# A change to a kernel

A Trainium2 kernel in raw Bass. Each change is traced through the code before it is run; then its result is given, and at the end why.

## The inputs

From the reference program:

~~~python
kernel_name = 'mk_recurrent_d2_jaxref_r8_7e8f4d'
~~~

The reference program's inputs, by name, type and shape:

~~~text
L0_attn_hs: float32 [4, 1024, 128]
L0_attn_ln1_g: float32 [128]
L0_attn_ln1_b: float32 [128]
L0_attn_ln2_g: float32 [128]
L0_attn_ln2_b: float32 [128]
L0_attn_ca_sub_w: float32 [2, 384, 128]
L0_attn_ca_Wl_w: float32 [1, 2]
L0_attn_ca_W_w: float32 [384, 128]
L0_attn_ca_B_w: float32 [384, 128]
L0_attn_ca_sub_b: float32 [2, 384]
L0_attn_ca_Wl_b: float32 [1, 2]
L0_attn_ca_W_b: float32 [384]
L0_attn_ca_B_b: float32 [384]
L0_attn_cp_sub_w: float32 [2, 128, 128]
L0_attn_cp_Wl_w: float32 [1, 2]
L0_attn_cp_W_w: float32 [128, 128]
L0_attn_cp_B_w: float32 [128, 128]
L0_attn_cp_sub_b: float32 [2, 128]
L0_attn_cp_Wl_b: float32 [1, 2]
L0_attn_cp_W_b: float32 [128]
L0_attn_cp_B_b: float32 [128]
L0_attn_cf_sub_w: float32 [2, 512, 128]
L0_attn_cf_Wl_w: float32 [1, 2]
L0_attn_cf_W_w: float32 [512, 128]
L0_attn_cf_B_w: float32 [512, 128]
L0_attn_cf_sub_b: float32 [2, 512]
L0_attn_cf_Wl_b: float32 [1, 2]
L0_attn_cf_W_b: float32 [512]
L0_attn_cf_B_b: float32 [512]
L0_attn_cm_sub_w: float32 [2, 128, 512]
L0_attn_cm_Wl_w: float32 [1, 2]
L0_attn_cm_W_w: float32 [128, 512]
L0_attn_cm_B_w: float32 [128, 512]
L0_attn_cm_sub_b: float32 [2, 128]
L0_attn_cm_Wl_b: float32 [1, 2]
L0_attn_cm_W_b: float32 [128]
L0_attn_cm_B_b: float32 [128]
L0_ffn_cn_w1: float32 [128, 128]
L0_ffn_cn_b1: float32 [128]
L0_ffn_cn_w2: float32 [128, 64]
L0_ffn_cn_b2: float32 [64]
L0_ffn_cn_w3: float32 [64, 32]
L0_ffn_cn_b3: float32 [32]
L0_ffn_cn_w4: float32 [32, 1]
L0_ffn_cn_b4: float32 [1]
L0_ffn_gc_w1: float32 [128, 64]
L0_ffn_gc_b1: float32 [64]
L0_ffn_gc_w2: float32 [64, 32]
L0_ffn_gc_b2: float32 [32]
L0_ffn_gc_w3: float32 [32, 1]
L0_ffn_gc_b3: float32 [1]
L0_ffn_adaptive_range: float32 [1]
L1_attn_Wq: float32 [128, 128]
L1_attn_Wk: float32 [128, 128]
L1_attn_Wv: float32 [128, 128]
L1_attn_Wo: float32 [128, 128]
L1_ffn_w1s: float32 [128, 512]
L1_ffn_w2s: float32 [128, 512]
L1_ffn_w3s: float32 [512, 128]
L1_ffn_W1: float32 [8, 128, 512]
L1_ffn_W2: float32 [8, 128, 512]
L1_ffn_W3: float32 [8, 512, 128]
L1_ffn_Wg: float32 [128, 8]
~~~

## The kernel

This version passes the check below. Parts that the changes do not touch are left out, as marked.

~~~python
from contextlib import ExitStack
import concourse.bass as bass
from concourse import mybir
ALU = mybir.AluOpType
ACT = mybir.ActivationFunctionType
AX = mybir.AxisListType
F32 = mybir.dt.float32
BF16 = mybir.dt.bfloat16
P = 128
B, S, D = 4, 1024, 128
T = B * S
NT = T // P
TPB = S // P
CH = 512
NC = T // CH
H, HD = 16, 8
PAIRS = B * H // 2
INTER = 512
NI = INTER // P
NE = 8
# ... lines 21 to 24 left out
MROWS = 65
SROWS = MROWS + 3
# ... lines 27 to 32 left out
def after(engine, semaphore, count):
    if isinstance(count, int) and count <= 0:
        return
    engine.wait_ge(semaphore, count)
def stage_weights(nc, sem, io, k):
    with ExitStack() as ctx:
        sb = lambda n, s, d=F32: ctx.enter_context(nc.sbuf_tensor(n, s, d))
        gs = {n: sb(f"gen_{n}", [P, GEN]) for n in ("s0", "s1", "W", "B")}
        gen = sb("gen_out", [P, GEN])
        wl = sb("wl", [P, 16])
# ... lines 43 to 49 stand in the diff
        loads = []
        for g in ("s0", "s1", "W", "B"):
            for n, at, cols in (("ca", W_CA, 3), ("cp", W_CP, 1), ("cf", W_CF, 4)):
                src = lin[n]["sub_w"][int(g[1])] if g[0] == "s" else lin[n][g + "_w"]
                loads.append((gs[g][:, at:at + cols * P].rearrange("p (c i) -> p c i", i=P),
                              src.rearrange("(c p) i -> p c i", p=P)))
            src = lin["cm"]["sub_w"][int(g[1])] if g[0] == "s" else lin["cm"][g + "_w"]
            loads.append((gs[g][:, W_CM:W_CM + INTER], src))
            for n, at, cols in (("ca", C_CA, 3), ("cp", C_CP, 1), ("cf", C_CF, 4), ("cm", C_CM, 1)):
                src = lin[n]["sub_b"][int(g[1])] if g[0] == "s" else lin[n][g + "_b"]
                loads.append((gs[g][:, at:at + cols], src.rearrange("(c p) -> p c", p=P)))
            for n, at, lo in (("ca", R_V, 256), ("cp", R_CP, 0), ("cm", R_CM, 0)):
                src = lin[n]["sub_b"][int(g[1])] if g[0] == "s" else lin[n][g + "_b"]
                loads.append((gs[g][:, at:at + P], src[lo:lo + P].partition_broadcast(P)))
        for j, n in enumerate(order):
            loads.append((wl[:, 2 * j:2 * j + 2], lin[n]["Wl_w"][0].partition_broadcast(P)))
# ... lines 66 to 70 left out
        xv = tokens(io["L0_attn_hs"])
        ln_cols = [(k.ln_cols[:, j:j + 1], io["L0_attn_" + n].rearrange("(p a) -> p a", a=1))
                   for j, n in enumerate(("ln1_g", "ln1_b", "ln2_g", "ln2_b"))]
        loads += ln_cols
        half = len(loads) // 2
        with nc.Block() as block:
            @block.sync
            def _(sp):
                for q in range(4):
                    sp.dma_start(k.x[:, 8 * q:8 * q + 8, :], xv[:, 8 * q:8 * q + 8, :]).then_inc(k.x_loaded[q], 16)
                for dst, src in loads[:half]:
                    sp.dma_start(dst, src).then_inc(loaded, 16)
            @block.scalar
# ... lines 84 to 89 stand in the diff
                    act.wait_ge(done, 4 * c + 4)
# ... lines 91 to 96 stand in the diff
                pool.memset(k.mask[:, :], 0.0).then_inc(consts0, 1)
                pool.memset(k.perm[:, :], 0.0).then_inc(consts0, 1)
                pool.memset(k.eps[:, :], EPS).then_inc(consts, 1)
                pool.memset(k.ones_row[:, :], 1.0).then_inc(consts, 1)
                pool.wait_ge(consts0, 5)
                for t in (k.ident, k.identb):
                    pool.affine_select(out=t[:, :], in_=t[:, :], compare_op=ALU.not_equal, fill=1.0, base=0,
                                       pattern=[[-1, P]], channel_multiplier=1).then_inc(consts, 1)
                pool.affine_select(out=k.mask[:, :], in_=k.mask[:, :], compare_op=ALU.is_ge, fill=BIG, base=0,
                                   pattern=[[-1, P]], channel_multiplier=1).then_inc(consts, 1)
                pool.affine_select(out=k.maskT[:, :], in_=k.maskT[:, :], compare_op=ALU.is_ge, fill=BIG, base=0,
                                   pattern=[[1, P]], channel_multiplier=-1).then_inc(consts, 1)
                n = 6
                for lo, at, sign in ((64, 0, 1.0), (96, 32, -1.0), (0, 64, -1.0), (32, 96, 1.0)):
                    pool.wait_ge(consts, n)
                    t = k.perm[lo:lo + 32, at:at + 32]
                    pool.affine_select(out=t, in_=t, compare_op=ALU.not_equal, fill=sign, base=0,
                                       pattern=[[-1, 32]], channel_multiplier=1).then_inc(consts, 1)
                    n += 1
            @block.vector
            def _(v):
                v.wait_ge(loaded, 16 * len(loads))
                for n, (at, cols, w) in enumerate(parts):
                    v.tensor_scalar(gen[:, at:at + cols], gs["s0"][:, at:at + cols], wl[:, w:w + 1], None,
                                    ALU.mult).then_inc(blended, 1)
                v.wait_ge(blended, len(parts))
                for n, (at, cols, w) in enumerate(parts):
                    v.scalar_tensor_tensor(out=gen[:, at:at + cols], in0=gs["s1"][:, at:at + cols],
                                           scalar=wl[:, w + 1:w + 2], in1=gen[:, at:at + cols],
                                           op0=ALU.mult, op1=ALU.add).then_inc(blended, 1)
                v.wait_ge(squashed, 1)
                v.tensor_tensor(gen[:, :], gen[:, :], gs["W"][:, :], ALU.mult).then_inc(scaled, 1)
# ... lines 129 to 137 left out
            def _(pe):
                pe.wait_ge(consts, 10)
                pe.wait_ge(scaled, 2)
                for n in range(16):
                    src = gen[:, n * P:(n + 1) * P] if n < 12 else l1w[:, n - 12, :]
                    pe.transpose(k.ps[:, n // 4, (n % 4) * P:(n % 4 + 1) * P], src, k.ident[:, :]).then_inc(done, 1)
# ... lines 144 to 181 left out
        sb = lambda n, s, d=F32: ctx.enter_context(nc.sbuf_tensor(n, s, d))
        w0, w1 = layer_norm_work(sb, "n0"), layer_norm_work(sb, "n1")
        h = sb("h_rows", [P, NT, D])
        s0, s1 = layer_norm_names(sem, "n0"), layer_norm_names(sem, "n1")
# ... lines 186 to 188 left out
            def _(v):
                layer_norm_vector(v, k.x, k.xn, w0, s0,
                                  lambda t: v.wait_ge(k.x_loaded[t // 8], 16) if t % 8 == 0 else None)
                layer_norm_vector(v, k.xn, h, w1, s1, lambda t: v.wait_ge(s0.out, t + 1))
                for c in range(NC):
                    v.wait_ge(h_turned, 4 * c + 4)
                    v.tensor_scalar(k.hT[:, c * CH:(c + 1) * CH], k.ps[:, 2 + c % 2, :], k.ln_cols[:, 0:1],
                                    k.ln_cols[:, 1:2], ALU.mult, ALU.add).then_inc(h_out, 1)
            @block.scalar
            def _(act):
                layer_norm_scalar(act, k, w0, s0)
                layer_norm_scalar(act, k, w1, s1)
                for c in range(NC):
                    act.wait_ge(xn_turned, 4 * c + 4)
                    act.copy(k.xnT[:, c * CH:(c + 1) * CH], k.ps[:, c % 2, :]).then_inc(xn_out, 1)
            @block.tensor
            def _(pe):
                turn_tensor(pe, k, k.xn, lambda t: pe.wait_ge(s0.out, t + 1), 0, xn_out, xn_turned)
                turn_tensor(pe, k, h, lambda t: pe.wait_ge(s1.out, t + 1), 2, h_out, h_turned)
def stage_qkv(nc, sem, k):
    with ExitStack() as ctx:
        sb = lambda n, s, d=F32: ctx.enter_context(nc.sbuf_tensor(n, s, d))
# ... lines 211 to 215 left out
        stored = [[sem(f"qk_stored{i}_{j}") for j in range(2)] for i in range(2)]
# ... lines 217 to 231 left out
            def _(act):
                for c in range(NC):
                    for i in range(2):
                        act.wait_ge(proj, 2 * c + i + 1)
                        after(act, chain[i], 5 * (c - 1))
                        act.activation(whole[i][:, c % 2, :], k.ps[:, 2 * (c % 2) + i, :], ACT.Identity,
                                       bias=k.bias_cols[:, i:i + 1]).then_inc(whole_out, 1)
# ... lines 239 to 255 left out
            def _(pool):
                split(pool, 1, lambda c: None)
# ... lines 258 to 288 left out
def stage_attention0(nc, sem, k):
    with ExitStack() as ctx:
        sb = lambda n, s, d=F32: ctx.enter_context(nc.sbuf_tensor(n, s, d))
        Q = [sb(f"q{i}", [P, 2, S], BF16) for i in range(4)]
        K = [sb(f"k{i}", [P, 2, S], BF16) for i in range(4)]
        V = [sb(f"v{i}", [P, TPB, 2, HD + 1]) for i in range(4)]
# ... lines 295 to 303 left out
        loaded = [sem(f"a_loaded{i}") for i in range(4)]
        shift_in = [sem(f"a_shift_in{i}") for i in range(4)]
        scored, maxed, split, shifted = sem("a_scored"), sem("a_maxed"), sem("a_split"), sem("a_shifted")
# ... lines 307 to 309 left out
        PV = k.ps[:, 7, :]
# ... lines 311 to 319 left out
        def has(r, j, ahead):
            return not (isinstance(r, int) and 4 * r + j + ahead >= PAIRS)
# ... lines 322 to 526 left out
        sb = lambda n, s, d=F32: ctx.enter_context(nc.sbuf_tensor(n, s, d))
        even, odd, over = sb("o_even", [P, T]), sb("o_odd", [P, T]), sb("o_over", [P, T])
# ... lines 529 to 531 left out
        total, inverse, joined, normed, rstored = (sem(f"p_{n}") for n in ("total", "inverse", "joined", "normed", "rstored"))
# ... lines 533 to 571 left out
            def _(pool):
                for b in range(B):
                    at = slice(b * S, (b + 1) * S)
                    pool.wait_ge(in_o[b], 32)
                    pool.tensor_tensor(even[:, at], even[:, at], odd[:, at], ALU.add).then_inc(joined, 1)
            @block.tensor
            def _(pe):
                for t in range(NT):
                    pe.wait_ge(normed, t // TPB + 1)
                    if t % 4 == 0:
                        after(pe, biased, t // 4 - 1)
                    pe.matmul(k.ps[:, t // 4 % 2, (t % 4) * P:(t % 4 + 1) * P], even[:, t * P:(t + 1) * P],
                              k.wT[:, W_CP:W_CP + P], start=True, stop=True).then_inc(proj, 1)
    with ExitStack() as ctx:
        sb = lambda n, s, d=F32: ctx.enter_context(nc.sbuf_tensor(n, s, d))
        w = layer_norm_work(sb, "n2")
        s = layer_norm_names(sem, "n2")
        rows = sb("h2_rows", [P, NT, D])
        hT = sb("h2T", [P, T])
        mid = sb("mid", [P, 4, CH])
        turned, hT_out, up, act_out, down, summed, s_out = (sem(f"m_{n}") for n in ("turned", "hT", "up", "act", "down", "summed", "s"))
# ... lines 593 to 636 left out
def stage_gate0(nc, sem, io, k):
    with ExitStack() as ctx:
        sb = lambda n, s, d=F32: ctx.enter_context(nc.sbuf_tensor(n, s, d))
# ... lines 640 to 657 left out
        loaded, small, gl_mm, gl_act, coef = (sem(f"g_{n}") for n in ("loaded", "small", "gl_mm", "gl_act", "coef"))
# ... lines 659 to 663 left out
            def _(sp):
                for dst, src in pre:
                    sp.dma_start(dst, src).then_inc(loaded, 16)
# ... lines 667 to 697 left out
            def _(pool):
                for n in range(CYCLES * NC):
                    at = slice(n % NC * CH, (n % NC + 1) * CH)
                    pool.wait_ge(moved, n + 1)
                    pool.tensor_tensor(k.xnT[:, at], k.xnT[:, at], move[:, n % 2, :], ALU.add).then_inc(stepped, 1)
# ... lines 703 to 752 left out
    stage_gate(nc, sem, k, "g0", k.xnT)
def stage_gate(nc, sem, k, tag, outT):
    with ExitStack() as ctx:
        sb = lambda n, s, d=F32: ctx.enter_context(nc.sbuf_tensor(n, s, d))
        sig, rows = sb(tag + "sig", [P, 2, CH]), sb(tag + "rows", [P, 2, CH])
        turned, sig_out, gated, weighed, added = (sem(f"{tag}_{n}") for n in ("turned", "sig", "gated", "weighed", "added"))
        with nc.Block() as block:
            @block.tensor
            def _(pe):
                for t in range(NT):
                    if t % 4 == 0:
                        after(pe, gated, t // 4 - 1)
                    pe.transpose(k.ps[:, t // 4 % 2, (t % 4) * P:(t % 4 + 1) * P], outT[:, t * P:(t + 1) * P],
                                 k.ident[:, :]).then_inc(turned, 1)
            @block.scalar
            def _(act):
                for c in range(NC):
                    act.wait_ge(turned, 4 * c + 4)
                    after(act, gated, c - 1)
                    act.activation(sig[:, c % 2, :], k.ps[:, c % 2, :], ACT.Sigmoid).then_inc(sig_out, 1)
            @block.vector
            def _(v):
                for c in range(NC):
                    v.wait_ge(sig_out, c + 1)
                    after(v, weighed, c - 1)
                    v.tensor_tensor(rows[:, c % 2, :], sig[:, c % 2, :], k.ps[:, c % 2, :], ALU.mult).then_inc(gated, 1)
            @block.gpsimd
            def _(pool):
                for c in range(NC):
                    r = rows[:, c % 2, :].rearrange("p (t d) -> p t d", d=D)
                    at = slice(4 * c, 4 * c + 4)
                    pool.wait_ge(gated, c + 1)
# ... lines 785 to 791 stand in the diff
        s = layer_norm_names(sem, "n3")
        turned, xnT_out = sem("n3_turned"), sem("n3_T")
        with nc.Block() as block:
            @block.vector
            def _(v):
                layer_norm_vector(v, k.x, k.xn, w, s, lambda t: None)
            @block.scalar
            def _(act):
                layer_norm_scalar(act, k, w, s)
                for c in range(NC):
                    act.wait_ge(turned, 4 * c + 4)
                    act.copy(k.xnT[:, c * CH:(c + 1) * CH], k.ps[:, c % 2, :]).then_inc(xnT_out, 1)
# ... lines 804 to 809 stand in the diff
        vr = sb("vr", [P, NT, D])
        probs = sb("probs1", [P, 2, S])
        probsT = sb("probsT1", [P, 2, S])
        outT = sb("outT1", [P, 2, P])
        nmax, bias, sums, inv = (sb("l1_" + n, [P, NT]) for n in ("nmax", "bias", "sums", "inv"))
        qk, qk_out, vv, v_out = (sem(f"l_{n}") for n in ("qk", "qk_out", "v", "v_out"))
        scored, maxed, biased, exped, inverse, normed, turned, turned_out, pv, pv_out, last, last_out = (
# ... lines 817 to 822 stand in the diff
                    for i in range(2):
                        after(pe, qk_out, 2 * (c - 1) + i)
                        pe.matmul(k.ps[:, 2 * (c % 2) + i, :], k.wT[:, 1536 + i * P:1536 + (i + 1) * P],
                                  k.xnT[:, c * CH:(c + 1) * CH], start=True, stop=True).then_inc(qk, 1)
                    after(pe, v_out, c - 1)
                    for t in range(4 * c, 4 * c + 4):
                        pe.matmul(k.ps[:, 4 + c % 2, (t % 4) * P:(t % 4 + 1) * P], k.xnT[:, t * P:(t + 1) * P],
                                  k.wT[:, 1536 + 2 * P:1536 + 3 * P], start=True, stop=True).then_inc(vv, 1)
            @block.scalar
            def _(act):
                for c in range(NC):
                    for i, dst in enumerate((qT, kT)):
                        act.wait_ge(qk, 2 * c + i + 1)
                        act.copy(dst[:, c * CH:(c + 1) * CH], k.ps[:, 2 * (c % 2) + i, :]).then_inc(qk_out, 1)
            @block.vector
            def _(v):
                for c in range(NC):
                    v.wait_ge(vv, 4 * c + 4)
                    v.tensor_copy(vr[:, 4 * c:4 * c + 4, :], k.ps[:, 4 + c % 2, :].rearrange("p (t d) -> p t d", d=D))\
                     .then_inc(v_out, 1)
# ... lines 843 to 847 left out
        upto = [sum(1 for x in turns if x[0] <= t) for t in range(NT)]
        with nc.Block() as block:
            @block.tensor
            def _(pe):
                def score(t):
# ... lines 853 to 855 left out
                    for c in range(0, n, CH):
                        m = min(CH, n - c)
                        diag = c + m == n
                        mm = pe.matmul(k.ps[:, 2 * (t % 2) + c // CH, 0:m], qT[:, t * P:(t + 1) * P],
                                       kT[:, b * S + c:b * S + c + m], start=True, stop=True)
                        if diag:
                            mm = pe.matmul(k.ps[:, 2 * (t % 2) + c // CH, m - P:m], k.identb[:, :], k.mask[:, :],
# ... lines 863 to 879 left out
                for t in range(NT):
# ... lines 881 to 885 left out
                    while n < len(turns) and turns[n][0] == t:
                        _, a, m = turns[n]
                        after(pe, turned_out, n - 1)
                        for i in range(m):
                            mm = pe.transpose(k.ps[:, 4 + n % 2, i * P:(i + 1) * P],
# ... lines 891 to 898 left out
            def _(v):
                for t in range(NT):
                    n = (t % TPB + 1) * P
                    v.wait_ge(scored, t + 1)
                    v.tensor_reduce(nmax[:, t:t + 1], k.ps[:, 2 * (t % 2):2 * (t % 2) + 2, :].rearrange("p a n -> p (a n)")[:, 0:n],
                                    AX.X, ALU.max, negate=True).then_inc(maxed, 1)
                    v.wait_ge(maxed, t + 1)
                    v.tensor_scalar(bias[:, t:t + 1], nmax[:, t:t + 1], SC, None, ALU.mult).then_inc(biased, 1)
# ... lines 907 to 911 left out
                    if t:
                        v.wait_ge(last, t)
                        v.tensor_copy(k.hs[:, t - 1, :], k.ps[:, 7, 0:P]).then_inc(last_out, 1)
                v.wait_ge(last, NT)
                v.tensor_copy(k.hs[:, NT - 1, :], k.ps[:, 7, 0:P]).then_inc(last_out, 1)
            @block.scalar
            def _(act):
                n = 0
                def pv_copy(t):
                    act.wait_ge(pv, t + 1)
                    after(act, last, t - 1)
                    act.copy(outT[:, t % 2, :], k.ps[:, 6, 0:P]).then_inc(pv_out, 1)
                for t in range(NT):
                    m = (t % TPB + 1) * P
                    act.wait_ge(biased, t + 1)
                    after(act, turned, upto[t - 2] if t >= 2 else 0)
# ... lines 928 to 930 left out
                        pv_copy(t - 1)
                    while n < len(turns) and turns[n][0] == t:
                        _, a, mm = turns[n]
                        act.wait_ge(turned, n + 1)
                        after(act, pv, t - 1)
# ... lines 936 to 1083 stand in the diff
        sem = lambda n: ctx.enter_context(nc.semaphore(n))
        k = Names()
        k.x, k.xn, k.hs = (sb(n, [P, NT, D]) for n in ("x", "xn", "hs"))
        k.xnT = sb("xnT", [P, T])
        k.wT = sb("wT", [P, 2048])
        k.ln_cols = sb("ln_cols", [P, 4])
# ... lines 1090 to 1096 stand in the diff
        dram = lambda n, s, d=F32: nc.dram_tensor(n, s, d, kind="Internal").ap()
# ... lines 1098 to 1117 stand in the diff
        + [f"L0_ffn_cn_{n}{i}" for i in range(1, 5) for n in "wb"] + [f"L0_ffn_gc_{n}{i}" for i in range(1, 4) for n in "wb"]
        + ["L0_ffn_adaptive_range", "L1_attn_Wq", "L1_attn_Wk", "L1_attn_Wv", "L1_attn_Wo", "L1_ffn_w1s", "L1_ffn_w2s",
           "L1_ffn_w3s", "L1_ffn_W1", "L1_ffn_W2", "L1_ffn_W3", "L1_ffn_Wg"])
def kernel(**inputs):
    import numpy as _np
    import concourse.bacc as _bacc
# ... lines 1124 to 1126 left out
    arrays, io = {}, {}
    for name in _INS:
        a = _np.ascontiguousarray(inputs[name])
        arrays[f"in_{name}_dram"] = a
        io[name] = nc.dram_tensor(f"in_{name}_dram", a.shape, _mybir.dt.from_np(a.dtype), kind="ExternalInput").ap()
    out = nc.dram_tensor("out_0_dram", (B, S, D), F32, kind="ExternalOutput").ap()
# ... lines 1133 to 1136 left out
~~~

## The check

Each version is built for the chip and then run in the instruction-level simulator with its race detector on. The run must end, and the outputs must be finite and agree with the reference within bounds. A version can fail by a data race, a semaphore race, a deadlock, NaN or inf, wrong values, a read of memory that it has not written, or a refusal by the build. The simulator fills memory that was never written with NaN and refuses most reads of bytes that still belong to an earlier tile.

## Change 1, to the kernel above

~~~diff
--- before.py
+++ after.py
@@ -43,7 +43,8 @@
         l1w = sb("l1w", [P, 4, P])
         loaded, consts, blended, squashed, scaled, done, turned = (
             sem(n) for n in ("w_loaded", "w_consts", "w_blended", "w_squashed", "w_scaled", "w_done", "w_turned"))
-        consts0 = sem("w_consts0")
+        consts0, emptied = sem("w_consts0"), sem("w_emptied")
+        empty = k.empty
         lin = {n: {m: io[f"L0_attn_{n}_{m}"] for m in ("sub_w", "Wl_w", "W_w", "B_w", "sub_b", "Wl_b", "W_b", "B_b")}
                for n in ("ca", "cp", "cf", "cm")}
         order = ("ca", "cp", "cf", "cm")
@@ -84,6 +85,9 @@
             def _(act):
                 for dst, src in loads[half:]:
                     act.dma_start(dst, src).then_inc(loaded, 16)
+                act.wait_ge(emptied, 1)
+                act.dma_start(k.xs_dram.rearrange("(i p) d -> p i d", p=P),
+                              empty[:, :].unsqueeze(1).broadcast_to([P, BLOCKS, D])).then_inc(k.rows_cleared, 16)
                 act.wait_ge(blended, 2 * len(parts))
                 act.activation(gen[:, :], gen[:, :], ACT.Tanh).then_inc(squashed, 1)
                 for c in range(2):
@@ -91,6 +95,7 @@
                     act.copy(k.wT[:, c * CH:(c + 1) * CH], k.ps[:, c, :]).then_inc(turned, 1)
             @block.gpsimd
             def _(pool):
+                pool.memset(empty[:, :], 0.0).then_inc(emptied, 1)
                 pool.memset(k.ident[:, :], 0.0).then_inc(consts0, 1)
                 pool.memset(k.identb[:, :], 0.0).then_inc(consts0, 1)
                 pool.memset(k.maskT[:, :], 0.0).then_inc(consts0, 1)
@@ -785,7 +790,7 @@
                     pool.tensor_tensor(k.hs[:, at, :], r, k.hs[:, at, :], ALU.mult).then_inc(weighed, 1)
                     pool.wait_ge(weighed, c + 1)
                     pool.tensor_tensor(k.x[:, at, :], k.x[:, at, :], k.hs[:, at, :], ALU.add).then_inc(added, 1)
-def stage_attention1(nc, sem, k):
+def stage_norm1(nc, sem, k):
     with ExitStack() as ctx:
         sb = lambda n, s, d=F32: ctx.enter_context(nc.sbuf_tensor(n, s, d))
         w = layer_norm_work(sb, "n3")
@@ -804,6 +809,7 @@
             @block.tensor
             def _(pe):
                 turn_tensor(pe, k, k.xn, lambda t: pe.wait_ge(s.out, t + 1), 0, xnT_out, turned)
+def stage_attention1(nc, sem, io, k):
     with ExitStack() as ctx:
         sb = lambda n, s, d=F32: ctx.enter_context(nc.sbuf_tensor(n, s, d))
         qT, kT = sb("qT", [P, T]), sb("kT", [P, T])
@@ -817,6 +823,13 @@
             sem(f"l_{n}") for n in ("scored", "maxed", "biased", "exped", "inverse", "normed", "turned", "turned_out",
                                     "pv", "pv_out", "last", "last_out"))
         with nc.Block() as block:
+            @block.sync
+            def _(sp):
+                for e in range(NE):
+                    sp.dma_start(k.W1[:, e, :], io["L1_ffn_W1"][e]).then_inc(k.experts_in, 16)
+                    sp.dma_start(k.W2[:, e, :], io["L1_ffn_W2"][e]).then_inc(k.experts_in, 16)
+                    sp.dma_start(k.W3[:, e, :, :], io["L1_ffn_W3"][e].rearrange("(c p) d -> p c d", p=P))\
+                      .then_inc(k.experts_in, 16)
             @block.tensor
             def _(pe):
                 for c in range(NC):
@@ -936,148 +949,315 @@
                         act.copy(probsT[:, t % 2, a * P:(a + mm) * P], k.ps[:, 4 + n % 2, 0:mm * P]).then_inc(turned_out, 1)
                         n += 1
                 pv_copy(NT - 1)
-def stage_experts(nc, sem, io, k, out):
+BLOCKS = 40
+UNROLL = 4
+def stage_route(nc, sem, io, k):
     with ExitStack() as ctx:
         sb = lambda n, s, d=F32: ctx.enter_context(nc.sbuf_tensor(n, s, d))
+        big = lambda n: sb(n, [P, NT, NE])
         wg = sb("wg", [P, NE])
-        expert = sb("expert", [P, NT, NE])
-        hundred = sb("hundred", [P, NT, NE])
-        logit, best = sb("logit", [P, NT, NE]), sb("best", [P, NT])
-        choice = sb("choice", [P, NT])
-        chosen = sb("chosen", [P, T])
-        W1, W2 = sb("W1", [P, NE + 1, INTER]), sb("W2", [P, NE + 1, INTER])
-        W3 = sb("W3", [P, NE + 1, NI, D])
-        loaded, wg_in, counted, scored, step, stored, spread = (
-            sem(f"e_{n}") for n in ("loaded", "wg_in", "counted", "scored", "step", "stored", "spread"))
+        logit, onehot, total, sum_a, sum_b = (big(n) for n in ("logit", "onehot", "total", "sum_a", "sum_b"))
+        best = sb("best", [P, NT])
+        index = sb("index", [P, NE])
+        steps = sb("steps", [P, NT])
+        blocks = sb("blocks", [P, BLOCKS])
+        over = sb("over", [P, NE, NT])
+        nb, cum_a, cum_b = sb("nb", [P, NE]), sb("cum_a", [P, NE]), sb("cum_b", [P, NE])
+        before, every = sb("before", [P, P]), sb("every", [P, P])
+        beyond, chosen = sb("beyond", [1, BLOCKS, NE]), sb("chosen", [1, BLOCKS])
+        place_f = sb("place_f", [P, NT])
+        wg_in, made0, made, scored, prefixed, placed = (sem(f"r_{n}") for n in ("wg_in", "made0", "made", "scored", "prefixed", "placed"))
+        step = sem("r_step")
         with nc.Block() as block:
             @block.sync
             def _(sp):
                 sp.dma_start(wg[:, :], io["L1_ffn_Wg"]).then_inc(wg_in, 16)
-                sp.dma_start(W1[:, 0, :], io["L1_ffn_w1s"]).then_inc(loaded, 16)
-                sp.dma_start(W2[:, 0, :], io["L1_ffn_w2s"]).then_inc(loaded, 16)
-                sp.dma_start(W3[:, 0, :, :], io["L1_ffn_w3s"].rearrange("(c p) d -> p c d", p=P)).then_inc(loaded, 16)
-                for e in range(NE):
-                    sp.dma_start(W1[:, e + 1, :], io["L1_ffn_W1"][e]).then_inc(loaded, 16)
-                    sp.dma_start(W2[:, e + 1, :], io["L1_ffn_W2"][e]).then_inc(loaded, 16)
-                    sp.dma_start(W3[:, e + 1, :, :], io["L1_ffn_W3"][e].rearrange("(c p) d -> p c d", p=P)).then_inc(loaded, 16)
-                sp.wait_ge(step, 7)
-                sp.dma_start(k.choice_dram.rearrange("(t p) -> p t", p=P), choice[:, :]).then_inc(stored, 16)
-                sp.wait_ge(stored, 16)
-                sp.dma_start(chosen[:, :], k.choice_dram.partition_broadcast(P)).then_inc(spread, 16)
-                sp.wait_ge(spread, 16)
-                sp.wait_ge(loaded, 16 * 3 * (NE + 1))
             @block.gpsimd
             def _(pool):
-                for e in range(NE):
-                    pool.memset(expert[:, :, e:e + 1], float(e)).then_inc(counted, 1)
+                pool.iota(index[:, :], pattern=[[-1, NE]], base=NE, channel_multiplier=0,
+                          allow_small_or_imprecise_dtypes=True).then_inc(made, 1)
+                pool.iota(steps[:, :], pattern=[[P, NT]], base=0, channel_multiplier=0,
+                          allow_small_or_imprecise_dtypes=True).then_inc(made, 1)
+                pool.iota(blocks[:, :], pattern=[[1, BLOCKS]], base=0, channel_multiplier=0,
+                          allow_small_or_imprecise_dtypes=True).then_inc(made, 1)
+                pool.memset(every[:, :], 1.0).then_inc(made, 1)
+                pool.memset(before[:, :], 1.0).then_inc(made0, 1)
+                pool.wait_ge(made0, 1)
+                pool.affine_select(out=before[:, :], in_=before[:, :], compare_op=ALU.is_gt, fill=0.0, base=0,
+                                   pattern=[[1, P]], channel_multiplier=-1).then_inc(made, 1)
+                for t in range(NT):
+                    pool.wait_ge(placed, 2)
+                    if t == 0:
+                        pool.wait_ge(k.rows_cleared, 16)
+                    pool.indirect_dma_start(k.xs_dram[:, :], bass.IndirectOffsetOnAxis(ap=k.place[:, t:t + 1], axis=0),
+                                            k.xn[:, t, :], None).then_inc(k.scattered, 16)
             @block.tensor
             def _(pe):
                 pe.wait_ge(wg_in, 16)
                 for t in range(NT):
                     pe.matmul(k.ps[:, 0, t * NE:(t + 1) * NE], k.xnT[:, t * P:(t + 1) * P], wg[:, :], start=True,
                               stop=True).then_inc(scored, 1)
+                pe.wait_ge(made, 5)
+                pe.wait_ge(step, 6)
+                hot = onehot[:, :, :].rearrange("p t e -> p (t e)")
+                pe.matmul(k.ps[:, 1, 0:NT * NE], before[:, :], hot, start=True, stop=True).then_inc(prefixed, 1)
+                pe.matmul(k.ps[:, 2, 0:NT * NE], every[:, :], hot, start=True, stop=True).then_inc(prefixed, 1)
             @block.vector
             def _(v):
+                n = [0]
+                def done(instruction):
+                    instruction.then_inc(step, 1)
+                    n[0] += 1
+                    v.wait_ge(step, n[0])
+                def wide(ap, at):
+                    return ap.unsqueeze(at).broadcast_to([P, NT, NE])
                 v.wait_ge(scored, NT)
-                v.tensor_copy(logit[:, :, :], k.ps[:, 0, 0:NT * NE].rearrange("p (t e) -> p t e", e=NE)).then_inc(step, 1)
-                v.wait_ge(step, 1)
-                v.tensor_reduce(best[:, :], logit[:, :, :], AX.X, ALU.max).then_inc(step, 1)
-                v.wait_ge(step, 2)
-                v.tensor_tensor(logit[:, :, :], logit[:, :, :], best[:, :].unsqueeze(2).broadcast_to([P, NT, NE]),
-                                ALU.is_equal).then_inc(step, 1)
-                v.wait_ge(counted, NE)
-                v.tensor_scalar(hundred[:, :, :], expert[:, :, :], -1.0, float(NE), ALU.mult, ALU.add).then_inc(step, 1)
-                v.wait_ge(step, 4)
-                v.tensor_tensor(logit[:, :, :], logit[:, :, :], hundred[:, :, :], ALU.mult).then_inc(step, 1)
-                v.wait_ge(step, 5)
-                v.tensor_reduce(best[:, :], logit[:, :, :], AX.X, ALU.max).then_inc(step, 1)
-                v.wait_ge(step, 6)
-                v.tensor_scalar(choice[:, :], best[:, :], -1.0, float(NE), ALU.mult, ALU.add).then_inc(step, 1)
-        xc = sb("xc", [P, 2, CH])
-        gel = sb("gel", [P, 3, CH])
-        hid = sb("hid", [P, 3, CH])
-        sig, rows = sb("e_sig", [P, CH]), sb("e_rows", [P, CH])
-        picked, up, gel_out, hid_out, down, sig_out, gated, weighed, added, sent = (
-            sem(f"e_{n}") for n in ("picked", "up", "gelu", "hid", "down", "sig", "gated", "weighed", "added", "sent"))
-        E1 = NE + 1
-        U = E1 * NI
+                done(v.tensor_copy(logit[:, :, :], k.ps[:, 0, 0:NT * NE].rearrange("p (t e) -> p t e", e=NE)))
+                done(v.tensor_reduce(best[:, :], logit[:, :, :], AX.X, ALU.max))
+                done(v.tensor_tensor(logit[:, :, :], logit[:, :, :], wide(best[:, :], 2), ALU.is_equal))
+                v.wait_ge(made, 5)
+                done(v.tensor_tensor(logit[:, :, :], logit[:, :, :], wide(index[:, :], 1), ALU.mult))
+                done(v.tensor_reduce(best[:, :], logit[:, :, :], AX.X, ALU.max))
+                done(v.tensor_tensor(onehot[:, :, :], logit[:, :, :], wide(best[:, :], 2), ALU.is_equal))
+                v.wait_ge(prefixed, 2)
+                done(v.tensor_copy(total[:, :, :], k.ps[:, 2, 0:NT * NE].rearrange("p (t e) -> p t e", e=NE)))
+                src, dst, by = total, sum_a, 1
+                while by < NT:
+                    done(v.tensor_copy(dst[:, 0:by, :], src[:, 0:by, :]))
+                    done(v.tensor_tensor(dst[:, by:NT, :], src[:, by:NT, :], src[:, 0:NT - by, :], ALU.add))
+                    src, dst, by = dst, sum_b if dst is sum_a else sum_a, 2 * by
+                upto, rank = src, dst
+                done(v.tensor_tensor(over[:, :, :], upto[:, NT - 1, :].unsqueeze(2).broadcast_to([P, NE, NT]),
+                                     steps[:, :].unsqueeze(1).broadcast_to([P, NE, NT]), ALU.is_gt))
+                done(v.tensor_reduce(nb[:, :], over[:, :, :], AX.X, ALU.add))
+                src, dst, by = nb, cum_a, 1
+                while by < NE:
+                    done(v.tensor_copy(dst[:, 0:by], src[:, 0:by]))
+                    done(v.tensor_tensor(dst[:, by:NE], src[:, by:NE], src[:, 0:NE - by], ALU.add))
+                    src, dst, by = dst, cum_b if dst is cum_a else cum_a, 2 * by
+                ends, starts = src, dst
+                done(v.tensor_tensor(rank[:, :, :], upto[:, :, :], total[:, :, :], ALU.subtract))
+                done(v.tensor_tensor(rank[:, :, :], rank[:, :, :],
+                                     k.ps[:, 1, 0:NT * NE].rearrange("p (t e) -> p t e", e=NE), ALU.add))
+                done(v.tensor_tensor(starts[:, :], ends[:, :], nb[:, :], ALU.subtract))
+                done(v.tensor_scalar(starts[:, :], starts[:, :], float(P), None, ALU.mult))
+                done(v.tensor_tensor(rank[:, :, :], rank[:, :, :], wide(starts[:, :], 1), ALU.add))
+                done(v.tensor_tensor(rank[:, :, :], rank[:, :, :], onehot[:, :, :], ALU.mult))
+                done(v.tensor_reduce(place_f[:, :], rank[:, :, :], AX.X, ALU.add))
+                v.tensor_copy(k.place[:, :], place_f[:, :]).then_inc(placed, 1)
+                done(v.tensor_tensor(beyond[:, :, :], blocks[0:1, :].unsqueeze(2).broadcast_to([1, BLOCKS, NE]),
+                                     ends[0:1, :].unsqueeze(1).broadcast_to([1, BLOCKS, NE]), ALU.is_ge))
+                done(v.tensor_reduce(chosen[:, :], beyond[:, :, :], AX.X, ALU.add))
+                v.tensor_scalar(k.block_expert[:, :], chosen[:, :], float(NE - 1), None, ALU.min).then_inc(placed, 1)
+def stage_experts(nc, sem, io, k, out):
+    with ExitStack() as ctx:
+        sb = lambda n, s, d=F32: ctx.enter_context(nc.sbuf_tensor(n, s, d))
+        xb = [sb(f"xb{i}", [P, D]) for i in range(UNROLL)]
+        xT, gel, hid, hidT = (sb("b_" + n, [P, 2, w]) for n, w in (("xT", P), ("gel", CH), ("hid", CH), ("hidT", CH)))
+        yb = sb("b_y", [P, 2, D])
+        x_in = [sem(f"b_x_in{i}") for i in range(UNROLL)]
+        stored = [sem(f"b_stored{i}") for i in range(2)]
+        turned, xT_out, up, gel_out, hid_out, hid_turned, hidT_out, down, y_out = (
+            sem(f"b_{n}") for n in ("turned", "xT", "up", "gelu", "hid", "hid_turned", "hidT", "down", "y"))
+        LAST = BLOCKS // UNROLL
+        def steps(engine, step):
+            for j in range(UNROLL):
+                step(0, j)
+            with engine.Fori(1, LAST - 1) as r:
+                for j in range(UNROLL):
+                    step(r, j)
+            for j in range(UNROLL):
+                step(LAST - 1, j)
+            for j in range(2):
+                step(LAST, j)
+        def has(r, j, ahead=0):
+            if not isinstance(r, int):
+                return True
+            return 0 <= UNROLL * r + j + ahead < BLOCKS
+        with nc.Block() as block:
+            @block.sync
+            def _(sp):
+                sp.wait_ge(k.scattered, 16 * NT)
+                def load(r, j):
+                    i = r * UNROLL + j
+                    after(sp, turned, i - 3)
+                    sp.dma_start(xb[j % UNROLL][:, :], k.xs_dram.rearrange("(i p) d -> i p d", p=P)[bass.ds(i, 1)]
+                                 .rearrange("i p d -> (i p) d")).then_inc(x_in[j % UNROLL], 16)
+                load(0, 0)
+                load(0, 1)
+                def step(r, j):
+                    i = r * UNROLL + j
+                    if has(r, j, 2):
+                        load(r, j + 2)
+                    if has(r, j, -2):
+                        sp.wait_ge(y_out, i - 1)
+                        sp.dma_start(k.ys_dram.rearrange("(i p) d -> i p d", p=P)[bass.ds(i - 2, 1)]
+                                     .rearrange("i p d -> (i p) d"), yb[:, j % 2, :]).then_inc(stored[j % 2], 16)
+                steps(sp, step)
+                for n in range(2):
+                    sp.wait_ge(stored[n], 16 * (BLOCKS // 2))
+            @block.tensor
+            def _(pe):
+                def turn_rows(r, j):
+                    i = r * UNROLL + j
+                    r, j = r + j // UNROLL, j % UNROLL
+                    pe.wait_ge(x_in[j], (r + 1) * 16)
+                    after(pe, xT_out, i)
+                    pe.transpose(k.ps[:, 7, 0:P], xb[j][:, :], k.ident[:, :]).then_inc(turned, 1)
+                pe.wait_ge(k.experts_in, 16 * 3 * NE)
+                turn_rows(0, 0)
+                def step(r, j):
+                    i = r * UNROLL + j
+                    if has(r, j, 1):
+                        turn_rows(r, j + 1)
+                    if has(r, j):
+                        e = pe.value_load(k.block_expert[0:1, bass.ds(i, 1)], min_val=0, max_val=NE - 1)
+                        pe.wait_ge(xT_out, i + 1)
+                        after(pe, hid_out, i - 1)
+                        for half, w in ((0, k.W1), (2, k.W2)):
+                            mm = pe.matmul(k.ps[:, half + j % 2, :], xT[:, j % 2, :],
+                                           w[:, bass.ds(e, 1), :].rearrange("p e n -> p (e n)"), start=True, stop=True)
+                        mm.then_inc(up, 1)
+                    if has(r, j, -1):
+                        pe.wait_ge(hid_out, i)
+                        after(pe, hidT_out, i - 2)
+                        o = (j - 1) % 2
+                        for n in range(NI):
+                            mm = pe.transpose(k.ps[:, 4 + o, n * P:(n + 1) * P], hid[:, o, n * P:(n + 1) * P], k.ident[:, :])
+                        mm.then_inc(hid_turned, 1)
+                    if has(r, j, -2):
+                        o = j % 2
+                        before = pe.value_load(k.block_expert[0:1, bass.ds(i - 2, 1)], min_val=0, max_val=NE - 1)
+                        pe.wait_ge(hidT_out, i - 1)
+                        after(pe, y_out, i - 2)
+                        for n in range(NI):
+                            mm = pe.matmul(k.ps[:, 6, 0:P], hidT[:, o, n * P:(n + 1) * P],
+                                           k.W3[:, bass.ds(before, 1), n, :].rearrange("p e n -> p (e n)"),
+                                           start=(n == 0), stop=(n == NI - 1))
+                        mm.then_inc(down, 1)
+                steps(pe, step)
+            @block.scalar
+            def _(act):
+                def step(r, j):
+                    i = r * UNROLL + j
+                    if has(r, j):
+                        act.wait_ge(up, i + 1)
+                        after(act, hid_out, i - 1)
+                        act.activation(gel[:, j % 2, :], k.ps[:, j % 2, :], ACT.Gelu).then_inc(gel_out, 1)
+                    if has(r, j, -1):
+                        o = (j - 1) % 2
+                        act.wait_ge(hid_turned, i)
+                        after(act, down, i - 2)
+                        act.copy(hidT[:, o, :], k.ps[:, 4 + o, :]).then_inc(hidT_out, 1)
+                steps(act, step)
+            @block.vector
+            def _(v):
+                def rows_out(r, j):
+                    i = r * UNROLL + j
+                    v.wait_ge(turned, i + 1)
+                    after(v, up, i - 1)
+                    v.tensor_copy(xT[:, j % 2, :], k.ps[:, 7, 0:P]).then_inc(xT_out, 1)
+                rows_out(0, 0)
+                def step(r, j):
+                    i = r * UNROLL + j
+                    if has(r, j, 1):
+                        rows_out(r, j + 1)
+                    if has(r, j):
+                        v.wait_ge(gel_out, i + 1)
+                        after(v, hid_turned, i - 1)
+                        v.tensor_tensor(hid[:, j % 2, :], gel[:, j % 2, :], k.ps[:, 2 + j % 2, :], ALU.mult).then_inc(hid_out, 1)
+                    if has(r, j, -2):
+                        v.wait_ge(down, i - 1)
+                        if not (isinstance(r, int) and r == 0):
+                            v.wait_ge(stored[j % 2], r * 32 + 16 * (j // 2 - 1))
+                        v.tensor_copy(yb[:, j % 2, :], k.ps[:, 6, 0:P]).then_inc(y_out, 1)
+                steps(v, step)
+    with ExitStack() as ctx:
+        sb = lambda n, s, d=F32: ctx.enter_context(nc.sbuf_tensor(n, s, d))
+        W1, W2, W3 = sb("W1s", [P, INTER]), sb("W2s", [P, INTER]), sb("W3s", [P, NI, D])
+        gel, hid = sb("s_gel", [P, 3, CH]), sb("s_hid", [P, 3, CH])
+        y, sig = sb("s_y", [P, 2, CH]), sb("s_sig", [P, 2, CH])
+        yr = sb("yr", [P, NT, D])
+        w_in, up, gel_out, hid_out, down, summed, sig_out, gated, weighed, added, sent = (
+            sem(f"s_{n}") for n in ("w_in", "up", "gelu", "hid", "down", "summed", "sig", "gated", "weighed", "added", "sent"))
+        gathered = [sem(f"s_gathered{c}") for c in range(NC)]
+        U = NC * NI
         ov = tokens(out)
         with nc.Block() as block:
+            @block.gpsimd
+            def _(pool):
+                for t in range(NT):
+                    pool.indirect_dma_start(yr[:, t, :], None, k.ys_dram[:, :],
+                                            bass.IndirectOffsetOnAxis(ap=k.place[:, t:t + 1], axis=0))\
+                        .then_inc(gathered[t // 4], 16)
+            @block.sync
+            def _(sp):
+                sp.dma_start(W1[:, :], io["L1_ffn_w1s"]).then_inc(w_in, 16)
+                sp.dma_start(W2[:, :], io["L1_ffn_w2s"]).then_inc(w_in, 16)
+                sp.dma_start(W3[:, :, :], io["L1_ffn_w3s"].rearrange("(c p) d -> p c d", p=P)).then_inc(w_in, 16)
+                for c in range(NC):
+                    sp.wait_ge(added, c + 1)
+                    sp.dma_start(ov[:, 4 * c:4 * c + 4, :], k.x[:, 4 * c:4 * c + 4, :]).then_inc(sent, 16)
+                sp.wait_ge(sent, 16 * NC)
             @block.tensor
             def _(pe):
-                def lower(c, u):
-                    e, i = u // NI, u % NI
-                    n = c * U + u
-                    pe.wait_ge(hid_out, n + 1)
-                    if u == 0:
-                        after(pe, gated, c)
+                def lower(u):
+                    c, i = u // NI, u % NI
+                    pe.wait_ge(hid_out, u + 1)
+                    if i == 0:
+                        after(pe, summed, c - 1)
                     for t in range(4):
-                        mm = pe.matmul(k.ps[:, 6, t * P:(t + 1) * P], hid[:, u % 3, t * P:(t + 1) * P], W3[:, e, i, :],
-                                       start=(u == 0 and t == 0), stop=True, skip_group_check=True)
+                        mm = pe.matmul(k.ps[:, 6 + c % 2, t * P:(t + 1) * P], hid[:, u % 3, t * P:(t + 1) * P],
+                                       W3[:, i, :], start=(i == 0 and t == 0), stop=True, skip_group_check=True)
                     mm.then_inc(down, 1)
-                with pe.Fori(0, NC) as c:
-                    for u in range(U):
-                        e, i = u // NI, u % NI
-                        n = c * U + u
-                        if i == 0:
-                            pe.wait_ge(picked, c * E1 + (e + 1))
-                        if u >= 3:
-                            pe.wait_ge(hid_out, n - 2)
-                        for b, w in ((2 * (u % 3), W1), (2 * (u % 3) + 1, W2)):
-                            mm = pe.matmul(k.ps[:, b, :], w[:, e, i * P:(i + 1) * P], xc[:, e % 2, :], start=True, stop=True)
-                        mm.then_inc(up, 1)
-                        if u >= 2:
-                            lower(c, u - 2)
-                    lower(c, U - 2)
-                    lower(c, U - 1)
+                pe.wait_ge(w_in, 48)
+                for u in range(U):
+                    c, i = u // NI, u % NI
+                    after(pe, hid_out, u - 2)
+                    for b, w in ((2 * (u % 3), W1), (2 * (u % 3) + 1, W2)):
+                        mm = pe.matmul(k.ps[:, b, :], w[:, i * P:(i + 1) * P], k.xnT[:, c * CH:(c + 1) * CH],
+                                       start=True, stop=True)
+                    mm.then_inc(up, 1)
+                    if u >= 2:
+                        lower(u - 2)
+                lower(U - 2)
+                lower(U - 1)
             @block.scalar
             def _(act):
-                with act.Fori(0, NC) as c:
-                    for u in range(U):
-                        n = c * U + u
-                        act.wait_ge(up, n + 1)
-                        if u >= 3:
-                            act.wait_ge(hid_out, n - 2)
-                        act.activation(gel[:, u % 3, :], k.ps[:, 2 * (u % 3), :], ACT.Gelu).then_inc(gel_out, 1)
-                    act.wait_ge(down, c * U + U)
-                    act.activation(sig[:, :], k.ps[:, 6, :], ACT.Sigmoid).then_inc(sig_out, 1)
+                for u in range(U):
+                    act.wait_ge(up, u + 1)
+                    after(act, hid_out, u - 2)
+                    act.activation(gel[:, u % 3, :], k.ps[:, 2 * (u % 3), :], ACT.Gelu).then_inc(gel_out, 1)
+                for c in range(NC):
+                    act.wait_ge(summed, c + 1)
+                    after(act, gated, c - 1)
+                    act.activation(sig[:, c % 2, :], k.hs2[:, c, :], ACT.Sigmoid).then_inc(sig_out, 1)
             @block.vector
             def _(v):
-                def pick(c, e):
-                    if e >= 2:
-                        v.wait_ge(up, c * U + (e - 1) * NI)
-                    if e == 0:
-                        v.tensor_copy(xc[:, 0, :], k.xnT[:, bass.ds(c * CH, CH)]).then_inc(picked, 1)
-                    else:
-                        v.scalar_tensor_tensor(out=xc[:, e % 2, :], in0=chosen[:, bass.ds(c * CH, CH)], scalar=float(e - 1),
-                                               in1=k.xnT[:, bass.ds(c * CH, CH)], op0=ALU.is_equal, op1=ALU.mult)\
-                         .then_inc(picked, 1)
-                with v.Fori(0, NC) as c:
-                    pick(c, 0)
-                    pick(c, 1)
-                    for u in range(U):
-                        n = c * U + u
-                        v.wait_ge(gel_out, n + 1)
-                        if u >= 3:
-                            v.wait_ge(down, n - 2)
-                        v.tensor_tensor(hid[:, u % 3, :], gel[:, u % 3, :], k.ps[:, 2 * (u % 3) + 1, :], ALU.mult)\
-                         .then_inc(hid_out, 1)
-                        if u % NI == NI - 1 and u // NI + 2 <= NE:
-                            pick(c, u // NI + 2)
+                def total(c):
+                    v.wait_ge(down, NI * (c + 1))
+                    v.wait_ge(gathered[c], 64)
+                    v.tensor_tensor(k.hs2[:, c, :], k.ps[:, 6 + c % 2, :],
+                                    yr[:, 4 * c:4 * c + 4, :].rearrange("p t d -> p (t d)"), ALU.add).then_inc(summed, 1)
+                for u in range(U):
+                    v.wait_ge(gel_out, u + 1)
+                    after(v, down, u - 2)
+                    v.tensor_tensor(hid[:, u % 3, :], gel[:, u % 3, :], k.ps[:, 2 * (u % 3) + 1, :], ALU.mult)\
+                     .then_inc(hid_out, 1)
+                    if u >= NI and u % NI == 3:
+                        total(u // NI - 1)
+                total(NC - 1)
+                for c in range(NC):
+                    at = slice(4 * c, 4 * c + 4)
+                    s1 = k.hs[:, at, :].rearrange("p t d -> p (t d)")
+                    xr = k.x[:, at, :].rearrange("p t d -> p (t d)")
+                    v.wait_ge(summed, NC)
+                    v.tensor_tensor(y[:, c % 2, :], k.hs2[:, c, :], s1, ALU.mult).then_inc(weighed, 1)
+                    v.wait_ge(weighed, c + 1)
                     v.wait_ge(sig_out, c + 1)
-                    v.tensor_tensor(rows[:, :], sig[:, :], k.ps[:, 6, :], ALU.mult).then_inc(gated, 1)
-                    r = rows[:, :].rearrange("p (t d) -> p t d", d=D)
-                    at = bass.ds(c * 4, 4)
+                    v.tensor_tensor(y[:, c % 2, :], y[:, c % 2, :], sig[:, c % 2, :], ALU.mult).then_inc(gated, 1)
                     v.wait_ge(gated, c + 1)
-                    v.tensor_tensor(r, r, k.hs[:, at, :], ALU.mult).then_inc(weighed, 1)
-                    v.wait_ge(weighed, c + 1)
-                    v.tensor_tensor(k.x[:, at, :], k.x[:, at, :], r, ALU.add).then_inc(added, 1)
-            @block.sync
-            def _(sp):
-                with sp.Fori(0, NC) as c:
-                    sp.wait_ge(added, c + 1)
-                    sp.dma_start(ov[:, bass.ds(c * 4, 4), :], k.x[:, bass.ds(c * 4, 4), :]).then_inc(sent, 16)
-                sp.wait_ge(sent, 16 * NC)
+                    v.tensor_tensor(xr, xr, y[:, c % 2, :], ALU.add).then_inc(added, 1)
 def build(nc, io, out):
     with ExitStack() as ctx:
         sb = lambda n, s, d=F32: ctx.enter_context(nc.sbuf_tensor(n, s, d))
@@ -1090,7 +1270,7 @@
         k.bias_cols, k.bias_rows = sb("bias_cols", [P, 9]), sb("bias_rows", [P, 3 * P])
         k.ident, k.identb = sb("ident", [P, P]), sb("identb", [P, P], BF16)
         k.mask, k.maskT = sb("mask", [P, P], BF16), sb("maskT", [P, P], BF16)
-        k.perm = sb("perm", [P, P])
+        k.perm, k.empty = sb("perm", [P, P]), sb("empty", [P, D])
         k.eps, k.ones_row = sb("eps", [P, 1]), sb("ones_row", [P, P])
         k.ps = ctx.enter_context(nc.psum_tensor("ps", [P, 8, CH], F32))
         k.x_loaded = [sem(f"x_loaded{q}") for q in range(4)]
@@ -1098,20 +1278,35 @@
         k.split_dram = [dram(f"split{i}", [PAIRS, 2, QROWS, S], BF16) for i in range(2)]
         k.o_dram = [dram(f"o{i}", [2 * PAIRS, HD + 1, S]) for i in range(2)]
         k.r_dram = dram("r", [2 * PAIRS, S])
-        k.choice_dram = dram("choices", [T])
-        stage_weights(nc, sem, io, k)
+        k.xs_dram, k.ys_dram = dram("sorted_x", [BLOCKS * P, D]), dram("sorted_y", [BLOCKS * P, D])
+        k.place = sb("place", [P, NT], mybir.dt.uint32)
+        k.block_expert = sb("block_expert", [1, BLOCKS], mybir.dt.int32)
+        k.rows_cleared, k.scattered, k.experts_in = sem("rows_cleared"), sem("scattered"), sem("experts_in")
+        early = []
+        def sem_early(name):
+            early.append(nc.alloc_semaphore(name=name))
+            return early[-1]
+        stage_weights(nc, sem_early, io, k)
         with ExitStack() as heads:
             k.v_rows = heads.enter_context(nc.sbuf_tensor("v_rows", [P, B, H // 2, TPB, 2, HD + 1], F32))
             k.v_pairs = k.v_rows[:, :, :, :, :, :].rearrange("p b a t h d -> p (b a) t h d")
             with ExitStack() as turned:
                 k.hT = turned.enter_context(nc.sbuf_tensor("hT", [P, T], F32))
-                stage_norms(nc, sem, io, k)
-                stage_qkv(nc, sem, k)
-            stage_attention0(nc, sem, k)
+                stage_norms(nc, sem_early, io, k)
+                stage_qkv(nc, sem_early, k)
+            stage_attention0(nc, sem_early, k)
+        nc.clear_and_free_semaphores(early)
+        nc.all_engine_barrier()
         stage_project(nc, sem, k)
         stage_gate0(nc, sem, io, k)
-        stage_attention1(nc, sem, k)
-        stage_experts(nc, sem, io, k, out)
+        stage_norm1(nc, sem, k)
+        stage_route(nc, sem, io, k)
+        with ExitStack() as experts:
+            k.W1, k.W2 = (experts.enter_context(nc.sbuf_tensor(n, [P, NE, INTER], F32)) for n in ("W1", "W2"))
+            k.W3 = experts.enter_context(nc.sbuf_tensor("W3", [P, NE, NI, D], F32))
+            stage_attention1(nc, sem, io, k)
+            k.hs2 = k.xn[:, :, :].rearrange("p (c t) d -> p c (t d)", t=4)
+            stage_experts(nc, sem, io, k, out)
 _INS = (["L0_attn_hs"] + [f"L0_attn_ln{i}_{n}" for i in (1, 2) for n in "gb"]
         + [f"L0_attn_{c}_{n}" for c in ("ca", "cp", "cf", "cm")
            for n in ("sub_w", "Wl_w", "W_w", "B_w", "sub_b", "Wl_b", "W_b", "B_b")]
~~~

### Trace

1. Hunks in order.
 - `stage_weights`: new `emptied`, `k.empty`; ACT DMAs zeros into `k.xs_dram`, incrementing `k.rows_cleared`; Pool gets a memset.
 - `stage_attention1` is split into `stage_norm1` and an attention part. SP there loads `k.W1/W2/W3` on `k.experts_in`.
 - `stage_route` is new: one-hot routing, prefix matmuls in banks 1 and 2, `k.place`, `k.block_expert`, 32 scatters.
 - `stage_experts` is rewritten: 40 blocks over banks 0 to 7, then a shared-expert block with gathers.
 - `build`: new DRAM and SBUF tensors, `sem_early`, a clear plus a barrier.

2. Clearing. `pool.memset(empty...)` increments `emptied`; ACT waits for 1 before its DMA. `consts0` still gets five increments, since the new memset uses another semaphore. The view `"(i p) d -> p i d"` is [128,40,128], as is the broadcast source, so all 5120 rows are named once. `k.xs_dram` is created before the call. `k.empty` is persistent and written once, so a late DMA read is harmless.

3. Routing values. After `is_equal` and the multiply by `index` (8 down to 1), `best` is the largest index, so `onehot` has exactly one 1 per token. It is the sixth `done`, matching `pe.wait_ge(step, 6)`. `made` gets three iotas, one memset and one select: 5. `before[k,m]` keeps 1 where m−k>0, so the matmul counts earlier partitions. Each output is 256 columns, inside one bank.

4. Are the scans left in the right buffer? For 32 tiles, `by` is 1,2,4,8,16 and destinations are a,b,a,b,a: `upto`=`sum_a`, `rank`=`sum_b`. For 8 experts: a,b,a: `ends`=`cum_a`, `starts`=`cum_b`. `total` and `nb` survive. `over` compares counts with 0,128,...,3968, so `nb` is the ceiling of count/128. The sum is at most 39, below 40. `place` stays below 5120, exact in fp32. Every dependent DVE pair has a wait through `done`, which the Trainium skill requires, since the drain does not make a same-engine read safe.

5. Scatter. Pool waits `placed` 2; both increments come from DVE, place first. It also waits `rows_cleared` 16 before the first scatter. Could unordered scatters collide? Ranks within an expert are distinct and expert regions are disjoint, so no row repeats. The skill says DMAs are ordered only by the completion semaphore. SP waits for `16 * NT`, the full total of 512, so the shared semaphore cannot be satisfied by partial counts. `k.xn` and `k.place` outlive the stage.

6. Expert weights. 24 DMAs, 384 increments; PE waits `16 * 3 * NE`=384. The buffers are allocated after the route buffers are released; the `wg` load had been waited for by PE. Space during attention: base 78424, printed attention buffers 67072, weights 49152: 194648 bytes, about 190 KiB against about 208 KiB. The left-out lines there are not counted.

7. Block pipeline, loads. `has` yields blocks 0 to 39 only; at r=10, j=0 runs the −1 part (39) and j=0,1 the −2 parts (38,39). SP loads block i+2 into slot (j+2)%4 after `turned` reaches i−1, meaning block i−2, the slot's previous user, has been transposed. PE waits `x_in[j]` for (r+1)*16. At j=3, `turn_rows(r,4)` becomes r+1, slot 0, right. One load per slot is in flight.

8. Block pipeline, banks. Bank 7: transpose i waits `xT_out` ≥ i. `xT` parity: copy i waits `up` ≥ i−1. Banks 0–3: matmul i waits `hid_out` ≥ i−1, which implies ACT read banks 0/1 for block i−2 before. Banks 4/5: step i waits `hidT_out` ≥ i−2, covering block i−3. Bank 6: waits `y_out` ≥ i−2, covering block i−3. `hid` waits `hid_turned` ≥ i−1; `hidT` waits `down` ≥ i−2. Increments sit on the last matmul, and the skill states matmuls complete in order.

9. Output stores. For block b=4r+j−2 the stores of that parity before it number b//2=2r+j//2−1; the code waits `r * 32 + 16 * (j // 2 - 1)`. r=1,j=0: 16 with b=2, right. Mid trip r=5,j=3: 160, b=21, ten stores, right. r=10,j=1: 304, b=39, nineteen, right. For r=0 only b=0,1 occur. SP ends on 320 per parity.

10. Deadlock? PE at step i needs `xT_out` i+1, from DVE's first item in step i−1, which needs `turned` i+1, PE's first item in step i−1. PE's `y_out` i−2 is DVE step i−1, needing `down` of block i−3 from PE step i−1. PE's hidT for block i−2 comes from ACT step i−1, fed by `hid_turned` from PE step i−1. SP's load of block i+1 sits in step i−1, behind only DVE step i−2. Every arrow points backwards; no cycle.

11. Operands. Tokens × INTER uses `xT` as lhsT [128,128] and W1 [128,512], one bank. W3 is laid out by `(c p)`, matching the `hidT` chunks, with start on n=0. `k.block_expert` is written by DVE in an earlier block, clipped to 7. Unused rows are zeros, giving zero through Gelu.

12. Shared part. PE banks 0–5 rotate by three behind `hid_out` u−2. Bank 6+c%2 waits `summed` c−1. `start` only at i=0,t=0 clears the bank bits; later column groups then overwrite, the skill's idiom. DVE `total(c)` at u=4c+7 waits `down` 4(c+1), available from earlier lowers. PE's first lower of chunk c waits for `total(c-2)`, run at u=4c−1, before it is needed. Gathers start after SP's store waits, and `gathered[c]` reaches 64 with four gathers. `k.hs2` overwrites `k.xn` only after the scatters finished.

13. Tail. `y[c%2]` is multiplied by `hs`, then `sig`, then added to `k.x`, each with a wait; `sig` reuse waits `gated` c−1. The formula equals the old one reordered. SP sends after `added`.

14. Early semaphores. `k.x_loaded`, `k.rows_cleared`, `k.scattered` and `k.experts_in` use `sem`, so they survive the clear. Printed early semaphores are waited on only inside their stages; the clear follows the attention block and a barrier follows it. The end of the attention stage is left out, so a late DMA increment there cannot be checked; this is the residual doubt.

15. Weighing. No printed fault was found. The riskiest new access is the dynamic read of `k.xs_dram`, closed by `sp.wait_ge(k.scattered, 16 * NT)` together with the `rows_cleared` wait. Lesser risk lies in the semaphore clear. The forecast is a pass.

Verdict before the run: it passes the check (chance of passing: 77 in 100).

### Result

The version passed the check.

## Why change 1 passed

A near version failed with a data race:

~~~text
RaceCondition: Single-core race (core 0)
WRITE(h_rows) without proper synchronization with prior op READ(empty) that updates rows_cleared to 16, but this WRITE only waited on rows_cleared >= 0. The prior op is SDMA packets on HWDGE queue of Activation (qActDynamicHW) engines 0,1,2,3,4,5,6,7,8,9,10,11,12,13,14,15 (#30 on engine 0).
Prior Instruction I-119 : ACT DMACopy wait:S[w_emptied]>=1 out=[dt.float32@sorted_x_set:[[128, 128], [16384, 40], [1, 128]]] in=[dt.float32@empty_set:[[128, 128], [0, 40], [1, 128]]] queue=qActDynamicHW mode=Copy oob_is_err=True cce_op=AluOpType.bypass single_packet=False ant_dge_precooked=True  update:S[rows_cleared]+=16
[cut]
~~~

From that version to this one:

~~~diff
--- before.py
+++ after.py
@@ -45,5 +45,5 @@
             sem(n) for n in ("w_loaded", "w_consts", "w_blended", "w_squashed", "w_scaled", "w_done", "w_turned"))
         consts0, emptied = sem("w_consts0"), sem("w_emptied")
-        empty = sb("empty", [P, D])
+        empty = k.empty
         lin = {n: {m: io[f"L0_attn_{n}_{m}"] for m in ("sub_w", "Wl_w", "W_w", "B_w", "sub_b", "Wl_b", "W_b", "B_b")}
                for n in ("ca", "cp", "cf", "cm")}
@@ -1271,5 +1271,5 @@
         k.ident, k.identb = sb("ident", [P, P]), sb("identb", [P, P], BF16)
         k.mask, k.maskT = sb("mask", [P, P], BF16), sb("maskT", [P, P], BF16)
-        k.perm = sb("perm", [P, P])
+        k.perm, k.empty = sb("perm", [P, P]), sb("empty", [P, D])
         k.eps, k.ones_row = sb("eps", [P, 1]), sb("ones_row", [P, P])
         k.ps = ctx.enter_context(nc.psum_tensor("ps", [P, 8, CH], F32))
~~~

The place that broke in the near version was the lifetime of the zero tile. ACT starts a DMA that reads `empty` into `k.xs_dram` and signals only `k.rows_cleared`. The first printed wait on that semaphore is `pool.wait_ge(k.rows_cleared, 16)` in `stage_route`, many stages later. So nothing printed at the end of `stage_weights` shows that the read has finished.

The near version took the tile from the stage's own scope, `empty = sb("empty", [P, D])`. When that scope closes, the bytes can be given out again. The message names the pair: a write of `h_rows` against READ(empty) by I-119, where the writer "only waited on rows_cleared >= 0". That `h_rows` was given the bytes of `empty` is the reading that fits; the addresses are not printed.

This version has `empty = k.empty`, with `sb("empty", [P, D])` made in `build`, whose scope spans all stages. No later tensor gets those bytes. The only printed write is the Pool memset, which ACT awaits through `act.wait_ge(emptied, 1)`.

The rule is a skill page's: a DMA is known to be complete only at its full semaphore increment. The message applies it. The DRAM side is held by the same late Pool wait before the first scatter. Whether the near version gives wrong numbers on a chip: not run.

The trace in hindsight. The forecast was right. Step 2 decided it: "`k.empty` is persistent and written once, so a late DMA read is harmless" is what the near run confirms. Step 15 ranked another access, the dynamic read of `k.xs_dram`, as riskiest.

Step 10 is false in "behind only DVE step i−2": the load of block i+1 also waits, by `after(sp, turned, i - 3)`, for `turned` ≥ i−2, which PE supplies by block i−3's transpose in its step i−4. That arrow also points backwards, so the no-cycle finding stands.

Step 6 (space) and step 14 (semaphore clear) rested on left-out lines. The pass settles both for the build and the simulator, not for a chip.

To carry over. When a change adds a DMA whose semaphore is first awaited in a later stage, check that its source tile's scope lasts until that wait, besides checking the order at its destination.
